# A change to a kernel

A Trainium2 kernel in raw Bass. Each change is traced through the code before it is run; then its result is given, and at the end why.

## The inputs

From the reference program:

~~~python
kernel_name = 'mk_xattn_seq_d4_seqx_r8_1d9a0a'
~~~

The reference program's inputs, by name, type and shape:

~~~text
x: float32 [16, 128, 256]
ctx_2048: float32 [16, 128, 256]
mask_1x1xSxS2_fc1: float32 [1, 1, 128, 128]
mask_Bx1xSxS2_ff1: float32 [16, 1, 128, 128]
L0_xattn_ln1_s: float32 [256]
L0_xattn_ln1_b: float32 [256]
L0_xattn_w_qkv: float32 [256, 768]
L0_xattn_b_qkv: float32 [768]
L0_xattn_w_ao: float32 [256, 256]
L0_xattn_b_ao: float32 [256]
L0_xattn_ln2_s: float32 [256]
L0_xattn_ln2_b: float32 [256]
L0_xattn_w_q: float32 [256, 256]
L0_xattn_b_q: float32 [256]
L0_xattn_w_kv: float32 [256, 512]
L0_xattn_b_kv: float32 [512]
L0_xattn_w_co: float32 [256, 256]
L0_xattn_b_co: float32 [256]
L0_xattn_ln3_s: float32 [256]
L0_xattn_ln3_b: float32 [256]
L0_xattn_w1: float32 [256, 1024]
L0_xattn_b1: float32 [1024]
L0_xattn_w2: float32 [1024, 256]
L0_xattn_b2: float32 [256]
L1_xattn_Wqkv0: float32 [3072, 128]
L1_xattn_Wqkv1: float32 [3072, 128]
L1_xattn_Winj0: float32 [3072, 128]
L1_xattn_Winj1: float32 [3072, 128]
L1_xattn_Wo: float32 [128, 1024]
L1_xattn_bo: float32 [128]
L1_xattn_r_w_bias: float32 [16, 64]
L2_xattn_Wq: float32 [16, 128]
L2_xattn_bq: float32 [16]
L2_xattn_Wk: float32 [16, 128]
L2_xattn_bk: float32 [16]
L2_xattn_Wv: float32 [128, 128]
L2_xattn_bv: float32 [128]
L3_xattn_theta_w: float32 [64, 128]
L3_xattn_theta_b: float32 [64]
L3_xattn_phi_w: float32 [64, 128]
L3_xattn_phi_b: float32 [64]
L3_xattn_g_w: float32 [64, 128]
L3_xattn_g_b: float32 [64]
L3_xattn_w_w: float32 [128, 64]
L3_xattn_w_b: float32 [128]
L3_xattn_bn_gamma: float32 [128]
L3_xattn_bn_beta: float32 [128]
L3_xattn_bn_mean: float32 [128]
L3_xattn_bn_var: float32 [128]
~~~

## The kernel

This version passes the check below. Parts that the changes do not touch are left out, as marked.

~~~python
from contextlib import ExitStack
import numpy as np
import concourse.bass as bass
from concourse import mybir
F32 = mybir.dt.float32
F32R = mybir.dt.float32r
ALU = mybir.AluOpType
ACT = mybir.ActivationFunctionType
AX = mybir.AxisListType
P = 128
B = 16
D = 256
# ... lines 13 to 16 left out
QUAD = 4
F0 = 1024
H1, HD1 = 16, 64
NQ = H1 * HD1
BANK = 512
class Event:
    def __init__(self, ctx, nc, name, per, unit=1, credit=1):
        self.sem = ctx.enter_context(nc.semaphore(name))
        self.per, self.unit, self.credit = per * unit, unit, credit
    def at(self, i, k=0):
        return self.sem, (i + 1) * self.per + (k + 1) * self.unit
class Banks:
# ... lines 29 to 35 left out
    def psum(self, name):
# ... lines 37 to 43 left out
    def out(self, name, i):
        j, k = self.place[name]
        return self.out_ev[j].at(i, k)
    def fills(self, name):
        return self.full_ev[self.place[name][0]].sem
# ... lines 49 to 57 left out
ROWS = {n: k * D for k, n in enumerate(("bv0", "bao", "bcv", "bco", "b2", "bvpg"))}
def program(nc, x, ctx_in, ctxT, smask, cmask, cols_in, rows_in, wqkv_in, wao_in, wq_in, wkv_in, wco_in,
            w1_in, w2_in, wz_in, wi_in, wo_in, wqk2_in, wvpg_in, theta_in, ww_in, out, dbg=None, phases="ABC"):
    with ExitStack() as ctx:
        def sb(name, shape, c=ctx):
            return c.enter_context(nc.sbuf_tensor(name, shape, F32))
        psum = ctx.enter_context(nc.psum_tensor("psum", [P, 8, BANK], F32))
# ... lines 65 to 96 left out
def layer0(nc, v):
    (psum, xs, ident, mean_w, cols, half_neg, col) = (v[n] for n in (
        "psum", "xs", "ident", "mean_w", "cols", "half_neg", "col"))
# ... lines 100 to 102 left out
    NB = 2
    TOK = NB * P
    R0 = B // NB
    U = NB * H0 // QUAD
    STEPS = 2 * U
    RE = 8
    PAIR_ROWS = 2 * HD0
    RH = 2
    with ExitStack() as ctx:
        def sb(name, shape):
            return ctx.enter_context(nc.sbuf_tensor(name, shape, F32))
        def sem(name):
            return ctx.enter_context(nc.semaphore(name))
        events = []
        def event(name, per, unit=1, credit=1):
            e = Event(ctx, nc, name, per, unit, credit)
            events.append(e)
            return e
# ... lines 121 to 125 left out
        rows = sb("rows", [P, ROWS["bvpg"]])
# ... lines 127 to 142 left out
        neg_max = sb("neg_max", [P, RE, QUAD])
# ... lines 144 to 161 left out
        score_bank = [psum[:, j, :] for j in range(QUAD)]
        turn_bank = psum[:, 4, :]
        pv_bank = psum[:, 5, :]
# ... lines 165 to 182 left out
        def out(name, i):
            bank, k = PLACE[name]
            return lin_out[bank].at(i - OFF[name], k)
# ... lines 186 to 211 left out
        scores_done, scores_mul, scores_add, max_done, exp_done, turned, probsT_done = (
            event(n, STEPS, credit=3) for n in (
                "scores_done", "scores_mul", "scores_add", "max_done", "exp_done", "turned", "probsT_done"))
        sums_done, pv_done, z_inverted, heads_out = (event(n, STEPS // QUAD, credit=3) for n in (
            "sums_done", "pv_done", "z_inverted", "heads_out"))
        (w_cols, w_rows, w_qkv, w_ao, w_kv, w_q, w_co, w_1, w_2, w_mask) = (
            sem(f"weights_in_{n}") for n in ("cols", "rows", "qkv", "ao", "kv", "q", "co", "1", "2", "mask"))
# ... lines 219 to 233 left out
        def pair(j, g, off):
# ... lines 235 to 252 left out
        def of_pair(event, i, p, a, u, per=1):
# ... lines 254 to 272 left out
        def _(sp):
# ... lines 274 to 306 left out
            sp.dma_start(rows[:, :], v["rows_in"][0:ROWS["bvpg"]].partition_broadcast(P)).then_inc(w_rows, 16)
# ... lines 308 to 400 left out
        def _(pe):
# ... lines 402 to 481 left out
            def scores(a, i, u, ri, n):
# ... lines 483 to 487 left out
                for h in range(QUAD):
                    half, t = divmod(h, 2)
                    for j in range(QUAD):
                        rows = slice(j * PAIR_ROWS, (j + 1) * PAIR_ROWS)
# ... lines 492 to 496 left out
            def turn(a, i, u, ri, n):
                pe.wait_ge(*exp_done.at(ri, n))
                pe.wait_ge(*probsT_done.at(ri, n - 1))
                for h in range(QUAD):
                    last = nc.tensor.transpose(turn_bank[:, h * P:(h + 1) * P],
                                               ring_e[:, n % RE, h * P:(h + 1) * P], ident[:, :])
                last.then_inc(turned.sem, 1)
# ... lines 504 to 514 left out
            def times_v(a, i, u, ri, n):
# ... lines 516 to 527 left out
                last.then_inc(pv_done.sem, 1)
# ... lines 529 to 578 left out
        def _(act):
# ... lines 580 to 616 left out
            def exponentials(a, i, u, ri, n):
                act.wait_ge(*max_done.at(ri, n))
                for h in range(QUAD):
                    e = ring_e[:, n % RE, h * P:(h + 1) * P]
                    last = nc.scalar.activation(e, e, ACT.Exp, bias=neg_max[:, n % RE, h:h + 1])
                last.then_inc(exp_done.sem, 1)
            def copy_turned(a, i, u, ri, n):
                act.wait_ge(*turned.at(ri, n))
                if n % QUAD == 0:
                    act.wait_ge(*pv_done.at(ri, n // QUAD - RE // QUAD))
                    act.wait_ge(*sums_done.at(ri, n // QUAD - RE // QUAD))
                nc.scalar.copy(ring_t[:, n % RE, :], turn_bank).then_inc(probsT_done.sem, 1)
            def early_rounding():
                act.wait_ge(l1_weights_in, 64)
                act.wait_ge(first_u_in, 16)
                for k in range(2):
                    for n, raw in enumerate(raws):
                        nc.scalar.copy(first_hi[:, n, 2 * k:2 * k + 2, :], early(raw)[k]).then_inc(early_hi, 1)
                    nc.scalar.copy(zu[0][:, k, :, :, :], early_inputs(k)).then_inc(early_zu_hi, 1)
# ... lines 636 to 691 left out
        def _(dve):
# ... lines 693 to 712 left out
            def spread_values(i, g, name, a, bias):
# ... lines 714 to 716 left out
                wait_of(dve, of_pair(pv_done, i - 1, g - 1, a, U - 1, QUAD))
# ... lines 718 to 746 left out
            def output(i, g, b):
                name = f"y{b}"
                dve.wait_ge(*full(name, i))
                if b == 0:
                    dve.wait_ge(*residual_biased[2].at(i))
                read_out(name, nc.vector.scalar_tensor_tensor(
                    out=xs[:, bass.ds(i * NB + b, 1), :].rearrange("p a d -> p (a d)"), in0=lin(name)[:, 0:D],
                    scalar=0.5, in1=x_mlp[:, b, :], op0=ALU.mult, op1=ALU.add), g)
            def multiply(a, i, u, ri, n):
# ... lines 756 to 760 left out
                dve.wait_ge(*turned.at(ri, n - RE))
                nc.vector.tensor_tensor(e, score_bank[n % QUAD].rearrange("p (h k) -> p h k", h=QUAD), mul, ALU.mult)\
                    .then_inc(scores_mul.sem, 1)
            def maxima(a, i, u, ri, n):
                dve.wait_ge(*scores_add.at(ri, n))
                nc.vector.tensor_reduce(neg_max[:, n % RE, :], ring_e[:, n % RE, :].rearrange("p (h k) -> p h k", h=QUAD),
                                        AX.X, ALU.max, negate=True).then_inc(max_done.sem, 1)
            def invert(a, i, u, ri, n):
                dve.wait_ge(*sums_done.at(ri, n // QUAD))
                dve.wait_ge(*pv_done.at(ri, n // QUAD))
                nc.vector.reciprocal(z_inv[:, :], pv_bank[:, 2 * P:4 * P]).then_inc(z_inverted.sem, 1)
            def divide(a, i, u, ri, n):
                b = u // QUAD
                dve.wait_ge(*pv_done.at(ri, n // QUAD))
# ... lines 775 to 884 left out
class Turns:
# ... lines 886 to 890 left out
    def psum(self, key):
        return self.banks[self.place[key][0]]
    def first(self, key):
# ... lines 894 to 901 left out
    def out(self, key, i=0):
        j, k = self.place[key]
        return self.out_sem[j], k + 1
    def fills(self, key):
        return self.full_sem[self.place[key][0]]
# ... lines 907 to 911 left out
def third_stage(nc, v, ctx, late, joins):
    (psum, xs, ident, half_neg, col) = (v[n] for n in ("psum", "xs", "ident", "half_neg", "col"))
# ... lines 914 to 917 left out
    prob, pT, x2, x2b, fin, vpg = (late[n] for n in ("l2_prob", "l2_pT", "x2", "x2b", "fin", "vpg"))
    def sb(name, shape):
        return ctx.enter_context(nc.sbuf_tensor(name, shape, F32))
    def sem(name):
        return ctx.enter_context(nc.semaphore("l2_" + name))
# ... lines 923 to 933 left out
    neg_max = sb("l2_neg_max", [P, 2, 2, 2])
    z_sum = sb("l2_z_sum", [P, 2, 2, 2])
    z_inv = sb("l2_z_inv", [P, 2, 2, 2])
    score_bank = [[psum[:, 2 * k + b, :] for b in range(2)] for k in range(2)]
# ... lines 938 to 952 left out
    work = Turns(ctx, nc, "l2_work", order, [psum[:, 6 + j, :] for j in range(2)])
# ... lines 954 to 957 left out
    copied = [sem(f"pT{b}_copied") for b in range(2)]
# ... lines 959 to 964 left out
        at = 2 * (n % 2) + b
# ... lines 966 to 990 left out
    def gpsimd(pool):
        def scale_and_shift():
            pool.tensor_scalar(bn[:, 0:1], col("bn_var"), EPS, None, ALU.add).then_inc(bn_step, 1)
            pool.tensor_tensor(bn[:, 3:4], col("w_b"), col("bn_mean"), ALU.subtract).then_inc(bn_step, 1)
# ... lines 995 to 1016 left out
    def tensor(pe):
        mm = nc.tensor.matmul
# ... lines 1019 to 1025 left out
        def queries_keys(i):
# ... lines 1027 to 1030 left out
            if i == ROUNDS - 1:
                pe.wait_ge(*work.out(("inv1",)))
                pe.wait_ge(*work.out(("inv0",)))
# ... lines 1034 to 1038 left out
            last.then_inc(work.fills(("qk", i)), 1)
        def values(n, b):
# ... lines 1041 to 1045 left out
            last.then_inc(work.fills(key), 1)
        def scores(n):
# ... lines 1048 to 1051 left out
            else:
                for b in range(2):
                    pe.wait_ge(copied[b], n - 1)
# ... lines 1055 to 1061 left out
        def thetas(n):
# ... lines 1063 to 1066 left out
            last.then_inc(work.fills(("t", n)), 1)
        def gram(n):
# ... lines 1069 to 1075 left out
            last.then_inc(work.fills(("g", n)), 1)
        def turn(n):
            for b in range(2):
                pe.wait_ge(probs_done, 2 * n + b + 1)
                for qt in range(2):
                    for kt in range(2):
                        last = nc.tensor.transpose(
                            score_bank[n % 2][b][:, kt * D + qt * P:kt * D + (qt + 1) * P],
                            prob[:, n % 2, b, qt * D + kt * P:qt * D + (kt + 1) * P], ident[:, :])
                last.then_inc(turned, 1)
# ... lines 1086 to 1091 left out
        def times_v(n):
            for b in range(2):
                pe.wait_ge(copied[b], n + 1)
            if n == 0:
                pe.wait_ge(*joins["product_free"])
# ... lines 1097 to 1102 left out
            last.then_inc(pv_done, 1)
        def heads(n):
# ... lines 1105 to 1108 left out
            last.then_inc(work.fills(("h", n)), 1)
# ... lines 1110 to 1129 left out
    def scalar(act):
# ... lines 1131 to 1138 left out
        def exponentials(n, b):
            act.wait_ge(max_done, 2 * n + b + 1)
            if n >= 2:
                act.wait_ge(turned, 2 * (n - 2) + b + 1)
# ... lines 1143 to 1147 left out
            last.then_inc(exp_done, 1)
# ... lines 1149 to 1160 left out
        def turned_out(n):
            act.wait_ge(turned, 2 * n + 1)
            if n > 0:
                act.wait_ge(pv_done, n)
            nc.scalar.copy(pT[:, 0, :], score_bank[n % 2][0]).then_inc(copied[0], 1)
        def read_heads(n):
# ... lines 1167 to 1169 left out
            nc.scalar.copy(hw[:, :], work.psum(("h", n))[:, 0:P]).then_inc(work.reads(("h", n)), 1)
# ... lines 1171 to 1185 left out
    def vector(dve):
        def maxima(n, b):
            dve.wait_ge(scores_done, 2 * n + b + 1)
            nc.vector.tensor_reduce(neg_max[:, n % 2, b, :],
                                    score_bank[n % 2][b].rearrange("p (t c) -> p t c", t=2), AX.X,
                                    ALU.max, negate=True).then_inc(max_done, 1)
        def inverse_sums(n, b):
            dve.wait_ge(exp_done, 2 * n + b + 1)
            if n >= 2:
                dve.wait_ge(probs_done, 2 * (n - 2) + b + 1)
            nc.vector.reciprocal(z_inv[:, n % 2, b, :], z_sum[:, n % 2, b, :]).then_inc(z_inv_done, 1)
        def turned_out(n):
            dve.wait_ge(turned, 2 * n + 2)
            if n > 0:
                dve.wait_ge(pv_done, n)
            nc.vector.tensor_copy(pT[:, 1, :], score_bank[n % 2][1]).then_inc(copied[1], 1)
# ... lines 1202 to 1209 left out
        def add_x(n):
            dve.wait_ge(pv_done, n + 1)
# ... lines 1212 to 1215 left out
        def output(n):
            if n == 0:
                dve.wait_ge(bn_step, 6)
            dve.wait_ge(maps_done, n + 1)
            dve.wait_ge(x2_biased, n + 1)
            if n >= 2:
                dve.wait_ge(out_written[n % 2], 16 * (n // 2))
            nc.vector.scalar_tensor_tensor(out=fin[:, n % 2, :, :], in0=last_map, scalar=bn[:, 2:3],
                                           in1=x2b[:, n % 2, :, :], op0=ALU.mult, op1=ALU.add).then_inc(out_made, 1)
# ... lines 1225 to 1241 left out
        def end():
            output(HALVES - 1)
        return maxima, inverse_sums, read_values, step, end
    return work, HALVES, sync, gpsimd, tensor, scalar, vector
def layers123(nc, v):
    (sb_, psum, xs, ident, mean_w, half_neg, col) = (v[n] for n in (
        "sb", "psum", "xs", "ident", "mean_w", "half_neg", "col"))
    (wz0_raw, wz1_raw, wi0_raw, wi1_raw, wzl0, wzl1, wil0, wil1, zu, first_hi) = (v[n] for n in (
        "wz0_raw", "wz1_raw", "wi0_raw", "wi1_raw", "wzl0", "wzl1", "wil0", "wil1", "zu", "first_hi"))
    NB = 2
# ... lines 1252 to 1259 stand in the diff
            return ctx.enter_context(nc.sbuf_tensor(name, shape, dt))
        def sem(name):
            return ctx.enter_context(nc.semaphore(name))
        events = []
        def event(name, per, unit=1):
            e = Event(ctx, nc, "l1_" + name, per, unit)
            events.append(e)
            return e
# ... lines 1268 to 1272 left out
        def high(name, tenants):
            with ExitStack() as later:
                for n, *shape in tenants:
                    late[n] = later.enter_context(nc.sbuf_tensor(n, [P, *shape], F32))
            return sb(name, [P, 3 * NQ], F32R)
        wo_raw, wol = place("wol", [P, PAIRS, P])
# ... lines 1279 to 1289 stand in the diff
        neg_max = sb("l1_neg_max", [P, RE, 2, 2])
        z_sum = sb("l1_z_sum", [P, RE, 2, 2])
        z_inv = sb("l1_z_inv", [P, RE, 2, 2])
# ... lines 1293 to 1301 stand in the diff
        tensors = ((wz[0][0], wz[1][0], wz0_raw), (wz[0][1], wz[1][1], wz1_raw),
                   (wi[0][0], wi[1][0], wi0_raw), (wi[0][1], wi[1][1], wi1_raw))
        def part(w, n):
            if PARTS[n][0] == "v":
                return w[:, 2 * NQ + int(PARTS[n][1]) * D:2 * NQ + (int(PARTS[n][1]) + 1) * D]
            at = int(PARTS[n][2]) * P
# ... lines 1308 to 1316 left out
                    else w[:, at:at + D]
            at = "qk".index(name[0]) * NQ + int(name[1]) * P
            return first_hi[:, 2 * s + c, "qk".index(name[0]), :] if (wp, name[1]) == (0, "0") else w[:, at:at + P]
        wo_hi, wo_lo, wo_in_place = (w[:, :, :].rearrange("p h o -> p (h o)") for w in (*wo, wo_raw))
# ... lines 1321 to 1330 stand in the diff
        split = [n for n in made if n[0] in "qk"]
        work = Banks(ctx, nc, "l1_work", names, [psum[:, 6 + j, :] for j in range(2)])
        events += work.full_ev + work.out_ev
        work_hi = event("work_hi", len(split))
        u_in = event("u_in", 1, 16)
        zu_hi = event("zu_hi", 2)
        zu_lo = event("zu_lo", 2)
# ... lines 1338 to 1355 stand in the diff
            for n in FILLS[t]:
                if n[-1] != "+":
                    found.append((n, i))
                elif not last:
                    found.append((n[:-1], i + 1))
            return found
# ... lines 1362 to 1371 stand in the diff
            tail(R1)
        block = ctx.enter_context(nc.Block())
        @block.sync
        def _(sp):
# ... lines 1376 to 1386 left out
        def _(pool):
            def norm(i, t, h):
                pool.wait_ge(*z_inv_done.at(i, 2 * t + h))
                e = prob[:, t % RE, h, :].rearrange("p (t c) -> p t c", t=2)
                pool.tensor_tensor(e, e, z_inv[:, t % RE, h, :].unsqueeze(2).broadcast_to([P, 2, D]), ALU.mult)\
                    .then_inc(probs_done.sem, 1)
# ... lines 1393 to 1395 left out
                pool.tensor_tensor(rstd[:, :], var_eps[:, :], half_neg[:, 0:4], ALU.pow).then_inc(rstd_done.sem, 1)
            def rest_part(n):
                for m, (hi, lo, raw) in enumerate(tensors[2:4]):
                    pool.wait_ge(hi_made, len(tensors) * n + m + 3)
# ... lines 1400 to 1411 stand in the diff
                norms3(0)
                for n in range(HALVES):
                    if n + 1 < HALVES:
                        norms3(n + 1)
                    if n == 1:
                        inverse_std(i, ("var",), work3)
                    bias3(n)
            for n in range(AT_ONCE):
                rest_part(n)
            pool.wait_ge(wo_hi_made, 1)
            pool.tensor_tensor(wo_lo, wo_in_place, wo_hi.bitcast(F32), ALU.subtract).then_inc(wo_lo_made, 1)
            rounds(pool, body, tail)
        @block.tensor
        def _(pe):
            mm = nc.tensor.matmul
            def project(i, name):
# ... lines 1428 to 1433 left out
                for c in range(2):
                    o = ps[:, c * D:(c + 1) * D]
                    for s in range(2):
                        for wp, xp in ((0, 0), (0, 1), (1, 0)):
                            flags = {"start": (s, wp, xp) == (0, 0, 0), "stop": (s, wp, xp) == (1, 1, 0)}
                            w = columns(s, wp, c, name)
                            if name[0] in "qk":
                                last = mm(o, w, zu[xp][:, s, c, :, :].rearrange("p b l -> p (b l)"), **flags)
# ... lines 1442 to 1487 stand in the diff
                    last = mm(wo_bank, wo[wp][:, pair, :], aT[ap][:, pair % 2, :, :].rearrange("p b d -> p (b d)"),
                              start=(pair, wp, ap) == (0, 0, 0), stop=(pair, wp, ap) == (PAIRS - 1, 1, 0))
                last.then_inc(wo_done.sem, 1)
            queries_keys3, values3, scores3, step3, end3 = tensor3(pe)
            def mean(i, name, bank=work):
                pe.wait_ge(*bank.free(name, i))
                pe.wait_ge(*y_done.at(i))
                mm(bank.psum(name), mean_w[:, :], y[:, :, :].rearrange("p b d -> p (b d)"),
                   start=True, stop=True).then_inc(bank.fills(name), 1)
            def variance(i, name, bank=work):
                pe.wait_ge(*bank.free(name, i))
                pe.wait_ge(*squared.at(i))
                for j in range(4):
                    last = mm(bank.psum(name)[:, j:j + 1], ysq[:, j // 2, j % 2 * P:(j % 2 + 1) * P],
                              mean_w[:, 0:1], start=True, stop=True)
                last.then_inc(bank.fills(name), 1)
            def spread(i, name, b, bank=work):
                pe.wait_ge(*bank.free(name, i))
                pe.wait_ge(*diagonal.at(i))
                for j in range(2):
# ... lines 1508 to 1545 stand in the diff
                    step3(n)
                    if n == 0:
                        mean(i, ("mean",), work3)
                    if n == 1:
                        variance(i, ("var",), work3)
                    if n == 2:
                        spread(i, ("inv0",), 0, work3)
                        spread(i, ("inv1",), 1, work3)
                end3()
            for name in AHEAD:
                project(0, name)
# ... lines 1557 to 1580 stand in the diff
                    nc.scalar.activation(tile_of(name)[0], work.psum(name), ACT.Identity,
                                         bias=col("rwb", int(name[1]))).then_inc(work_hi.sem, 1)
                else:
                    nc.scalar.activation(tile_of(name)[0], work.psum(name), ACT.Identity, scale=SCALE)\
                        .then_inc(work_hi.sem, 1)
            def round_z(i):
                if not isinstance(i, int) or i > 0:
                    act.wait_ge(*work.full("v3b1", i - 1))
                nc.scalar.copy(zu[0][:, 0, :, :, :], xs[:, bass.ds(i * NB, NB), :].rearrange(
                    "p b (c l) -> p c b l", c=2)).then_inc(zu_hi.sem, 1)
            def round_u(i):
                act.wait_ge(*u_in.at(i - 1))
                nc.scalar.copy(zu[0][:, 1, :, :, :], ub[:, :, :].rearrange("p b (c l) -> p c b l", c=2))\
                    .then_inc(zu_hi.sem, 1)
            def round_part(n):
# ... lines 1596 to 1623 stand in the diff
                end3()
            round_part(0)
            for name in AHEAD[:2]:
                round_work(0, name)
            for n in range(1, AT_ONCE):
                round_part(n)
            act.wait_ge(wo_in, 16)
            nc.scalar.copy(wo_hi, wo_in_place).then_inc(wo_hi_made, 1)
# ... lines 1632 to 1654 stand in the diff
                    nc.vector.tensor_copy(tile_of(name), work.psum(name)).then_inc(work.reads(name), 1)
                    return
                dve.wait_ge(*work_hi.at(i, split.index(name)))
                hi, lo = tile_of(name)
                if name[0] == "q":
                    nc.vector.scalar_tensor_tensor(out=lo, in0=work.psum(name), scalar=col("rwb", int(name[1])),
                                                   in1=hi.bitcast(F32), op0=ALU.add, op1=ALU.subtract)\
                        .then_inc(work.reads(name), 1)
                else:
                    nc.vector.scalar_tensor_tensor(out=lo, in0=work.psum(name), scalar=SCALE, in1=hi.bitcast(F32),
                                                   op0=ALU.mult, op1=ALU.subtract).then_inc(work.reads(name), 1)
# ... lines 1666 to 1670 left out
            def rest_u(i):
                dve.wait_ge(*zu_hi.at(i, 1))
                nc.vector.tensor_tensor(zu[1][:, 1, :, :, :], ub[:, :, :].rearrange("p b (c l) -> p c b l", c=2),
                                        zu[0][:, 1, :, :, :].bitcast(F32), ALU.subtract).then_inc(zu_lo.sem, 1)
            def residual(i):
                dve.wait_ge(*wo_done.at(i - 1, PAIRS - 1))
# ... lines 1677 to 1681 left out
                last.then_inc(y_done.sem, 1)
            maxima3, inverse_sums3, read_values3, step3, end3 = vector3(dve)
            def centre(i, name, bank=work):
                dve.wait_ge(*bank.full(name, i))
                yy = y[:, :, :].rearrange("p b d -> p (b d)")
                nc.vector.tensor_tensor(yy, yy, bank.psum(name), ALU.subtract).then_inc(bank.reads(name), 1)
                dve.wait_ge(*bank.out(name, i))
                nc.vector.tensor_tensor(ysq[:, :, :], y[:, :, :], y[:, :, :], ALU.mult).then_inc(squared.sem, 1)
            def read_variance(i, name, bank=work):
                dve.wait_ge(*bank.full(name, i))
                nc.vector.tensor_scalar(var_eps[:, :], bank.psum(name)[:, 0:4], EPS, None, ALU.add)\
                    .then_inc(bank.reads(name), 1)
# ... lines 1694 to 1699 left out
            def output(i, name, b, first=False, bank=work):
                dve.wait_ge(*bank.full(name, i))
                ps = bank.psum(name)[:, 0:D]
                to = y[:, b, :] if first else xs[:, bass.ds((i - 1) * NB + b, 1), :].rearrange("p a d -> p (a d)")
                nc.vector.tensor_tensor(to, y[:, b, :], ps, ALU.mult).then_inc(bank.reads(name), 1)
            def rest_part(n):
                for m, (hi, lo, raw) in enumerate(tensors[0:2]):
# ... lines 1707 to 1753 stand in the diff
                for n in range(HALVES):
                    step3(n)
                    if n == 0:
                        centre(i, ("mean",), work3)
                    if n == 1:
                        read_variance(i, ("var",), work3)
                    if n == 2:
                        make_diagonal(i)
                        output(i, ("inv0",), 0, bank=work3)
# ... lines 1763 to 1772 left out
def layout(inputs):
# ... lines 1774 to 1785 left out
    for name, (at, n) in COLS.items():
# ... lines 1787 to 1790 left out
    rows = np.concatenate([L0("b_qkv")[2 * D:], L0("b_ao"), L0("b_kv")[D:], L0("b_co"), L0("b2"),
# ... lines 1792 to 1817 left out
~~~

## The check

Each version is built for the chip and then run in the instruction-level simulator with its race detector on. The run must end, and the outputs must be finite and agree with the reference within bounds. A version can fail by a data race, a semaphore race, a deadlock, NaN or inf, wrong values, a read of memory that it has not written, or a refusal by the build. The simulator fills memory that was never written with NaN and refuses most reads of bytes that still belong to an earlier tile.

## Change 1, to the kernel above

~~~diff
--- before.py
+++ after.py
@@ -1252,8 +1252,7 @@
     R1 = B // NB
     PAIRS = H1 // 2
     STEPS = PAIRS * NB
-    RE = 2
-    L_T, L_V, L_W = 1, 2, 4
+    RE = 4
     SCALE = HD1 ** -0.5
     with ExitStack() as ctx:
         def sb(name, shape, dt=F32):
@@ -1279,11 +1278,11 @@
         wz = [[high(f"wzh{c}", LATE_3[c]) for c in range(2)], [wzl0, wzl1]]
         wi = [[high(f"wih{c}", LATE_3[2 + c]) for c in range(2)], [wil0, wil1]]
         wo = [sb("woh", [P, PAIRS, P], F32R), wol]
-        q = [sb(f"q{p}", [P, 2, 2, NB, P], F32R) for p in ("h", "l")]
-        k = [sb(f"k{p}", [P, 2, 2, NB, P], F32R) for p in ("h", "l")]
+        q = [sb(f"q{p}", [P, 2, NB, P], F32R) for p in ("h", "l")]
+        k = [sb(f"k{p}", [P, 2, NB, P], F32R) for p in ("h", "l")]
         vs = sb("vs", [P, 2, NB, 2, 4 * HD1])
         prob = sb("prob", [P, RE, 2, BANK])
-        pT = sb("pT", [P, 2, BANK])
+        pT = sb("pT", [P, NB, 2, BANK])
         aT = [sb(f"aT{p}", [P, 2, NB, D], F32R) for p in ("h", "l")]
         ub = v["ub"]
         y, ysq = (sb(f"l1_{n}", [P, NB, D]) for n in ("y", "ysq"))
@@ -1293,9 +1292,8 @@
         var_eps = sb("l1_var_eps", [P, 4])
         rstd = sb("l1_rstd", [P, 4])
         diag = ysq[:, :, :].rearrange("p b (h c) -> p (b h) c", h=2)
-        score_bank = [psum[:, j, :] for j in range(2)]
-        turn_bank = [psum[:, 2 + j, :] for j in range(2)]
-        pv_bank = psum[:, 4, 0:D]
+        score_bank = [[psum[:, 2 * b + h, :] for h in range(2)] for b in range(NB)]
+        pv_bank = psum[:, 4, :]
         wo_bank = psum[:, 5, :]
         PARTS = ["qk1", "qk2", "v1", "qk3", "qk4", "v2", "qk5", "qk6", "v3", "qk7"]
         AT_ONCE = 2
@@ -1321,10 +1319,10 @@
         wo_in = sem("l1_wo_in")
         hi_made, z_lo_made, i_lo_made, wo_hi_made, wo_lo_made = (sem(n) for n in (
             "weights_hi_made", "z_weights_lo_made", "i_weights_lo_made", "wo_hi_made", "wo_lo_made"))
-        FILLS = [("q1", "k1"), ("v0b1", "q2"), ("k2",), ("v1b0", "q3"), ("k3", "v1b1"), ("q4", "mean"), ("k4",),
-                 ("v2b0", "q5", "var"), ("k5",), ("v2b1", "q6"), ("k6", "v3b0"), ("q7", "k7"), ("v3b1", "inv0"),
-                 ("inv1",), ("q0+", "k0+"), ("v0b0+",)]
-        T_Y, T_CENTRE, T_READ, T_DIAG, T_ZU = 2, 6, 8, 9, 13
+        FILLS = [("q1", "k1", "v0b1"), ("q2", "k2", "v1b0"), ("q3", "k3", "v1b1", "mean"),
+                 ("q4", "k4", "v2b0", "var"), ("q5", "k5", "v2b1"), ("q6", "k6", "v3b0", "inv0"),
+                 ("q7", "k7", "inv1", "v3b1"), ("q0+", "k0+", "v0b0+")]
+        T_Y, T_READ, T_DIAG, T_ZU = 1, 3, 4, 6
         AHEAD = ["q0", "k0", "v0b0"]
         names = AHEAD + [n for fills in FILLS for n in fills if n[-1] != "+"]
         made = [n for n in names if n[0] in "qkv" and n != "var"]
@@ -1338,18 +1336,17 @@
         scores_done, max_done, exp_done, z_inv_done, probs_done, turned = (event(n, 2 * STEPS) for n in (
             "scores_done", "max_done", "exp_done", "z_inv_done", "probs_done", "turned"))
         copied = [event(f"pT{h}_copied", STEPS) for h in range(2)]
-        pv_done = event("pv_done", STEPS)
-        aT_hi = event("aT_hi", STEPS)
-        aT_lo = event("aT_lo", STEPS)
+        pv_done = event("pv_done", PAIRS)
+        aT_hi = event("aT_hi", PAIRS)
+        aT_lo = event("aT_lo", PAIRS)
         wo_done = event("wo_done", PAIRS)
         y_done = event("y_done", 1)
         centred = event("centred", 1)
         squared = event("squared", 1)
         rstd_done = event("rstd_done", 1)
         diagonal = event("diagonal", 1)
-        joins = {"work_free": [work.out(n, R1 - 1) for n in ("inv0", "inv1")], "product_free": y_done.at(R1),
-                 "scores_free": ((exp_done.at(R1 - 1, 2 * STEPS - 1),),
-                                 tuple(copied[h].at(R1 - 1, STEPS - 1) for h in range(2)))}
+        joins = {"work_free": [work.out(n, R1 - 1) for n in names[-2:]], "product_free": y_done.at(R1),
+                 "scores_free": tuple(tuple(copied[h].at(R1 - 1, STEPS - NB + b) for h in range(2)) for b in range(NB))}
         work3, HALVES, sync3, gpsimd3, tensor3, scalar3, vector3 = third_stage(nc, v, ctx, late, joins)
         def fills(i, t, last):
             found = []
@@ -1362,10 +1359,11 @@
         def is_made(name):
             return name in made
         def tile_of(name):
-            slot = int(name[1]) % 2
             if name[0] == "v":
-                return vs[:, slot, int(name[3]), :, :].rearrange("p c f -> p (c f)")
-            return [w[:, slot, :, :, :].rearrange("p c b l -> p (c b l)") for w in (q if name[0] == "q" else k)]
+                return vs[:, int(name[1]) % 2, int(name[3]), :, :].rearrange("p c f -> p (c f)")
+            return [w[:, :, :, :].rearrange("p c b l -> p (c b l)") for w in (q if name[0] == "q" else k)]
+        def behind(i, n, by):
+            return (i, n - by) if n >= by else (i - 1, n - by + PAIRS)
         def rounds(eng, body, tail):
             for i in range(R1):
                 body(i, first=i == 0, last=i == R1 - 1)
@@ -1400,12 +1398,14 @@
                     pool.tensor_tensor(part(lo, n), part(raw, n), part(hi, n).bitcast(F32), ALU.subtract)\
                         .then_inc(i_lo_made, 1)
             def body(i, first, last):
-                for t in range(STEPS):
-                    for h in range(2):
-                        norm(i, t, h)
-                    if first and t < len(PARTS) - AT_ONCE:
-                        rest_part(t + AT_ONCE)
-                    if t == T_READ:
+                for n in range(PAIRS):
+                    for b in range(NB):
+                        for h in range(2):
+                            norm(i, NB * n + b, h)
+                        t = NB * n + b
+                        if first and t < len(PARTS) - AT_ONCE:
+                            rest_part(t + AT_ONCE)
+                    if n == T_READ:
                         inverse_std(i, "var")
             def tail(i):
                 scale_and_shift()
@@ -1442,46 +1442,51 @@
                             else:
                                 last = mm(o, zu[xp][:, s, c, int(name[3]), :], w, **flags)
                 last.then_inc(work.fills(name), 1)
-            def scores(i, t):
-                pair, b = divmod(t, NB)
+            def scores(i, n, b):
                 if b == 0:
-                    pe.wait_ge(*work.out(f"q{pair}", i))
-                    pe.wait_ge(*work.out(f"k{pair}", i))
-                pe.wait_ge(*exp_done.at(i, 2 * t - 1))
+                    pe.wait_ge(*work.out(f"q{n}", i))
+                    pe.wait_ge(*work.out(f"k{n}", i))
+                for h in range(2):
+                    pe.wait_ge(*copied[h].at(i, NB * (n - 2) + b))
                 for qt in range(2):
                     for qp, kp in ((0, 0), (0, 1), (1, 0)):
                         for h in range(2):
                             rows = slice(h * HD1, (h + 1) * HD1)
-                            last = mm(score_bank[h][:, qt * D:(qt + 1) * D], q[qp][rows, pair % 2, qt, b, :],
-                                      k[kp][rows, pair % 2, :, b, :], start=(qp, kp) == (0, 0),
-                                      stop=(qp, kp) == (1, 0))
+                            last = mm(score_bank[b][h][:, qt * D:(qt + 1) * D], q[qp][rows, qt, b, :],
+                                      k[kp][rows, :, b, :], start=(qp, kp) == (0, 0), stop=(qp, kp) == (1, 0))
                             if (qt, qp, kp) == (1, 1, 0):
                                 last.then_inc(scores_done.sem, 1)
-            def turn(i, t):
+            def turn(i, n, b):
+                t = NB * n + b
                 for h in range(2):
                     pe.wait_ge(*probs_done.at(i, 2 * t + h))
-                    pe.wait_ge(*copied[h].at(i, t - 1))
+                    if (i, n) == (R1 - 1, PAIRS - 1):
+                        pe.wait_ge(*copied[h].at(i, t - NB))
+                    else:
+                        pe.wait_ge(*exp_done.at(i, 2 * (t + NB) + h))
                     for qt in range(2):
                         for kt in range(2):
-                            last = nc.tensor.transpose(turn_bank[h][:, kt * D + qt * P:kt * D + (qt + 1) * P],
+                            last = nc.tensor.transpose(score_bank[b][h][:, kt * D + qt * P:kt * D + (qt + 1) * P],
                                                        prob[:, t % RE, h, qt * D + kt * P:qt * D + (kt + 1) * P],
                                                        ident[:, :])
                     last.then_inc(turned.sem, 1)
-            def times_v(i, t):
-                pair, b = divmod(t, NB)
-                if t % 4 < 2:
-                    pe.wait_ge(*work.out(f"v{pair // 2}b{b}", i))
-                for h in range(2):
-                    pe.wait_ge(*copied[h].at(i, t))
-                pe.wait_ge(*aT_lo.at(i, t - 1))
-                for kt in range(2):
+            def times_v(i, n):
+                if n % 2 == 0:
+                    for b in range(NB):
+                        pe.wait_ge(*work.out(f"v{n // 2}b{b}", i))
+                pe.wait_ge(*aT_lo.at(i, n - 1))
+                for b in range(NB):
                     for h in range(2):
-                        at = (2 * (pair % 2) + h) * HD1
-                        last = mm(pv_bank[h * HD1:(h + 1) * HD1, :], vs[:, pair // 2 % 2, b, kt, at:at + HD1],
-                                  pT[:, h, kt * D:(kt + 1) * D], start=kt == 0, stop=kt == 1)
+                        pe.wait_ge(*copied[h].at(i, NB * n + b))
+                    for kt in range(2):
+                        for h in range(2):
+                            at = (2 * (n % 2) + h) * HD1
+                            last = mm(pv_bank[h * HD1:(h + 1) * HD1, b * D:(b + 1) * D],
+                                      vs[:, n // 2 % 2, b, kt, at:at + HD1], pT[:, b, h, kt * D:(kt + 1) * D],
+                                      start=kt == 0, stop=kt == 1)
                 last.then_inc(pv_done.sem, 1)
             def times_wo(i, pair):
-                pe.wait_ge(*aT_lo.at(i, NB * pair + NB - 1))
+                pe.wait_ge(*aT_lo.at(i, pair))
                 if pair == 0:
                     pe.wait_ge(*y_done.at(i))
                 for wp, ap in ((0, 0), (0, 1), (1, 0)):
@@ -1508,38 +1513,46 @@
                     last = mm(bank.psum(name)[:, j * P:(j + 1) * P], mean_w[:, :],
                               diag[:, 2 * b + j, :], start=True, stop=True)
                 last.then_inc(bank.fills(name), 1)
+            def fill(found):
+                for name, r in found:
+                    if is_made(name):
+                        project(r, name)
+                    elif name == "mean":
+                        mean(r, name)
+                    elif name == "var":
+                        variance(r, name)
+                    else:
+                        spread(r, name, int(name[3]))
             def body(i, first, last):
-                for t in range(STEPS):
-                    scores(i, t)
-                    if t >= L_V or not first:
-                        times_v(i, t - L_V)
-                    if t >= L_T or not first:
-                        turn(i, t - L_T)
-                    if first and t == L_W:
+                for n in range(PAIRS):
+                    f = fills(i, n, last)
+                    scores(i, n, 0)
+                    scores(i, n, 1)
+                    if n >= 2 or not first:
+                        times_v(*behind(i, n, 2))
+                    fill(f[0:1])
+                    fill(f[1:2])
+                    if n >= 1 or not first:
+                        turn(*behind(i, n, 1), 0)
+                    if first and n == 2:
                         pe.wait_ge(wo_lo_made, 1)
-                    if t % 2 == 0 and (t >= L_W or not first):
-                        times_wo(i, (t - L_W) // 2) if t >= L_W else times_wo(i - 1, (t - L_W) // 2 + PAIRS)
-                    for name, r in fills(i, t, last):
-                        if is_made(name):
-                            project(r, name)
-                        elif name == "mean":
-                            mean(r, name)
-                        elif name == "var":
-                            variance(r, name)
-                        else:
-                            spread(r, name, int(name[3]))
-                    if last and t == STEPS - 2:
-                        queries_keys3(0)
-                    if last and t == STEPS - 1:
-                        values3(0, 0)
-                        values3(0, 1)
+                    if n >= 2 or not first:
+                        times_wo(*behind(i, n, 2))
+                    fill(f[2:])
+                    if n >= 1 or not first:
+                        turn(*behind(i, n, 1), 1)
+                if last:
+                    queries_keys3(0)
+                    values3(0, 0)
+                    values3(0, 1)
             def tail(i):
-                times_v(i - 1, STEPS - 2)
-                turn(i - 1, STEPS - 1)
+                times_v(i - 1, PAIRS - 2)
+                turn(i - 1, PAIRS - 1, 0)
+                turn(i - 1, PAIRS - 1, 1)
                 times_wo(i - 1, PAIRS - 2)
                 scores3(0)
                 values3(1, 0)
-                times_v(i - 1, STEPS - 1)
+                times_v(i - 1, PAIRS - 1)
                 values3(1, 1)
                 times_wo(i - 1, PAIRS - 1)
                 for n in range(HALVES):
@@ -1557,24 +1570,24 @@
             rounds(pe, body, tail)
         @block.scalar
         def _(act):
-            def exponentials(i, t, h):
+            def exponentials(i, n, b, h):
+                t = NB * n + b
                 act.wait_ge(*max_done.at(i, 2 * t + h))
                 act.wait_ge(*turned.at(i, 2 * (t - RE) + h))
                 for qt in range(2):
                     last = nc.scalar.activation(prob[:, t % RE, h, qt * D:(qt + 1) * D],
-                                                score_bank[h][:, qt * D:(qt + 1) * D], ACT.Exp,
+                                                score_bank[b][h][:, qt * D:(qt + 1) * D], ACT.Exp,
                                                 bias=neg_max[:, t % RE, h, qt:qt + 1],
                                                 accum_out=z_sum[:, t % RE, h, qt:qt + 1])
                 last.then_inc(exp_done.sem, 1)
-            def copy_turned(i, t):
-                act.wait_ge(*turned.at(i, 2 * t))
-                act.wait_ge(*pv_done.at(i, t - 1))
-                nc.scalar.copy(pT[:, 0, :], turn_bank[0]).then_inc(copied[0].sem, 1)
-            def round_heads(i, t):
-                pair, b = divmod(t, NB)
-                act.wait_ge(*pv_done.at(i, t))
-                act.wait_ge(*wo_done.at(i, pair - 2))
-                nc.scalar.copy(aT[0][:, pair % 2, b, :], pv_bank).then_inc(aT_hi.sem, 1)
+            def copy_turned(i, n, b):
+                act.wait_ge(*turned.at(i, 2 * (NB * n + b)))
+                act.wait_ge(*pv_done.at(i, n - 1))
+                nc.scalar.copy(pT[:, b, 0, :], score_bank[b][0]).then_inc(copied[0].sem, 1)
+            def round_heads(i, n):
+                act.wait_ge(*pv_done.at(i, n))
+                act.wait_ge(*wo_done.at(i, n - 2))
+                nc.scalar.copy(aT[0][:, n % 2, :, :].rearrange("p b d -> p (b d)"), pv_bank).then_inc(aT_hi.sem, 1)
             def round_work(i, name):
                 act.wait_ge(*work.full(name, i))
                 if name[0] == "q":
@@ -1596,28 +1609,37 @@
                 for hi, lo, raw in tensors:
                     nc.scalar.copy(part(hi, n), part(raw, n)).then_inc(hi_made, 1)
             def body(i, first, last):
-                for t in range(STEPS):
-                    exponentials(i, t, 0)
-                    exponentials(i, t, 1)
-                    if t >= L_T or not first:
-                        copy_turned(i, t - L_T)
-                    if t >= L_V or not first:
-                        round_heads(i, t - L_V)
-                    if t == T_ZU and not last:
+                for n in range(PAIRS):
+                    f = fills(i, n, last)
+                    exponentials(i, n, 0, 0)
+                    exponentials(i, n, 0, 1)
+                    if n >= 2 or not first:
+                        round_heads(*behind(i, n, 2))
+                    if f:
+                        round_work(f[0][1], f[0][0])
+                    exponentials(i, n, 1, 0)
+                    if f:
+                        round_work(f[1][1], f[1][0])
+                    if n >= 1 or not first:
+                        copy_turned(*behind(i, n, 1), 0)
+                    exponentials(i, n, 1, 1)
+                    if n >= 1 or not first:
+                        copy_turned(*behind(i, n, 1), 1)
+                    if n == T_ZU and not last:
                         round_z(i + 1)
                         round_u(i + 1)
-                    for name, r in fills(i, t, last):
-                        if name in split:
-                            round_work(r, name)
-                    if first and t + AT_ONCE < len(PARTS):
-                        round_part(t + AT_ONCE)
+                    if first:
+                        for m in range(NB * n, NB * n + NB):
+                            if m + AT_ONCE < len(PARTS):
+                                round_part(m + AT_ONCE)
             read_queries_keys3, exponentials3, step3, end3 = scalar3(act)
             def tail(i):
                 read_queries_keys3(0)
-                round_heads(i - 1, STEPS - 2)
-                copy_turned(i - 1, STEPS - 1)
+                round_heads(i - 1, PAIRS - 2)
+                copy_turned(i - 1, PAIRS - 1, 0)
+                copy_turned(i - 1, PAIRS - 1, 1)
                 exponentials3(0, 0)
-                round_heads(i - 1, STEPS - 1)
+                round_heads(i - 1, PAIRS - 1)
                 exponentials3(0, 1)
                 for n in range(HALVES):
                     step3(n)
@@ -1632,23 +1654,24 @@
             rounds(act, body, tail)
         @block.vector
         def _(dve):
-            def maxima(i, t, h):
+            def maxima(i, n, b, h):
+                t = NB * n + b
                 dve.wait_ge(*scores_done.at(i, 2 * t + h))
-                nc.vector.tensor_reduce(neg_max[:, t % RE, h, :], score_bank[h].rearrange("p (t c) -> p t c", t=2),
+                nc.vector.tensor_reduce(neg_max[:, t % RE, h, :], score_bank[b][h].rearrange("p (t c) -> p t c", t=2),
                                         AX.X, ALU.max, negate=True).then_inc(max_done.sem, 1)
-            def inverse_sums(i, t, h):
+            def inverse_sums(i, n, b, h):
+                t = NB * n + b
                 dve.wait_ge(*exp_done.at(i, 2 * t + h))
                 dve.wait_ge(*probs_done.at(i, 2 * (t - RE) + h))
                 nc.vector.reciprocal(z_inv[:, t % RE, h, :], z_sum[:, t % RE, h, :]).then_inc(z_inv_done.sem, 1)
-            def copy_turned(i, t):
-                dve.wait_ge(*turned.at(i, 2 * t + 1))
-                dve.wait_ge(*pv_done.at(i, t - 1))
-                nc.vector.tensor_copy(pT[:, 1, :], turn_bank[1]).then_inc(copied[1].sem, 1)
-            def rest_heads(i, t):
-                pair, b = divmod(t, NB)
-                dve.wait_ge(*aT_hi.at(i, t))
-                nc.vector.tensor_tensor(aT[1][:, pair % 2, b, :], pv_bank, aT[0][:, pair % 2, b, :].bitcast(F32),
-                                        ALU.subtract).then_inc(aT_lo.sem, 1)
+            def copy_turned(i, n, b):
+                dve.wait_ge(*turned.at(i, 2 * (NB * n + b) + 1))
+                dve.wait_ge(*pv_done.at(i, n - 1))
+                nc.vector.tensor_copy(pT[:, b, 1, :], score_bank[b][1]).then_inc(copied[1].sem, 1)
+            def rest_heads(i, n):
+                dve.wait_ge(*aT_hi.at(i, n))
+                hi, lo = (w[:, n % 2, :, :].rearrange("p b d -> p (b d)") for w in aT)
+                nc.vector.tensor_tensor(lo, pv_bank, hi.bitcast(F32), ALU.subtract).then_inc(aT_lo.sem, 1)
             def rest_work(i, name):
                 if name[0] == "v":
                     dve.wait_ge(*work.full(name, i))
@@ -1707,47 +1730,61 @@
                     dve.wait_ge(hi_made, len(tensors) * n + m + 1)
                     nc.vector.tensor_tensor(part(lo, n), part(raw, n), part(hi, n).bitcast(F32), ALU.subtract)\
                         .then_inc(z_lo_made, 1)
+            def rests(found, first):
+                for name, r in found:
+                    if is_made(name):
+                        rest_work(r, name)
+                    elif name == "mean":
+                        centre(r, name)
+                    elif name == "var":
+                        read_variance(r, name)
+                    else:
+                        output(r, name, int(name[3]), first)
             def body(i, first, last):
-                for t in range(STEPS):
-                    maxima(i, t, 0)
-                    maxima(i, t, 1)
-                    if first and 0 < t <= len(PARTS) - AT_ONCE:
-                        rest_part(t - 1 + AT_ONCE)
-                    if t >= L_T or not first:
-                        copy_turned(i, t - L_T)
-                    inverse_sums(i, t, 0)
-                    inverse_sums(i, t, 1)
-                    if t >= L_V or not first:
-                        rest_heads(i, t - L_V)
-                    if t == T_Y:
+                for n in range(PAIRS):
+                    f = fills(i, n, last)
+                    maxima(i, n, 0, 0)
+                    maxima(i, n, 0, 1)
+                    maxima(i, n, 1, 0)
+                    maxima(i, n, 1, 1)
+                    inverse_sums(i, n, 0, 0)
+                    inverse_sums(i, n, 0, 1)
+                    if n >= 2 or not first:
+                        rest_heads(*behind(i, n, 2))
+                    rests(f[0:1], first)
+                    if n >= 1 or not first:
+                        copy_turned(*behind(i, n, 1), 0)
+                    inverse_sums(i, n, 1, 0)
+                    rests(f[1:2], first)
+                    inverse_sums(i, n, 1, 1)
+                    if n >= 1 or not first:
+                        copy_turned(*behind(i, n, 1), 1)
+                    rests(f[2:], first)
+                    if first:
+                        for m in range(NB * n, NB * n + NB):
+                            if 0 < m <= len(PARTS) - AT_ONCE:
+                                rest_part(m - 1 + AT_ONCE)
+                    if n == T_Y:
                         if first:
                             nc.vector.memset(y[:, :, :], 0.0).then_inc(y_done.sem, 1)
                         else:
                             residual(i)
-                    if t == T_ZU and not last:
+                    if n == T_ZU and not last:
                         rest_z(i + 1)
                         rest_u(i + 1)
-                    if t == T_DIAG:
+                    if n == T_DIAG:
                         make_diagonal(i)
-                    for name, r in fills(i, t, last):
-                        if is_made(name):
-                            rest_work(r, name)
-                        elif name == "mean":
-                            centre(r, name)
-                        elif name == "var":
-                            read_variance(r, name)
-                        else:
-                            output(r, name, int(name[3]), first)
             def tail(i):
+                rest_heads(i - 1, PAIRS - 2)
                 read_values3(0, 0)
-                rest_heads(i - 1, STEPS - 2)
-                copy_turned(i - 1, STEPS - 1)
+                copy_turned(i - 1, PAIRS - 1, 0)
                 read_values3(0, 1)
+                copy_turned(i - 1, PAIRS - 1, 1)
                 maxima3(0, 0)
                 maxima3(0, 1)
                 inverse_sums3(0, 0)
                 read_values3(1, 0)
-                rest_heads(i - 1, STEPS - 1)
+                rest_heads(i - 1, PAIRS - 1)
                 inverse_sums3(0, 1)
                 read_values3(1, 1)
                 residual(i)
~~~

### Trace

1. Hunks in order.
- Constants: `RE` 2 to 4; `L_T, L_V, L_W` go.
- Buffers: `q`, `k` lose their slot axis, `pT` gains a `b` axis, `prob` grows with `RE`.
- PSUM: `score_bank[b][h]` is bank 2b+h (0-3), `turn_bank` goes, `pv_bank` is all of bank 4.
- `FILLS` has 8 entries; `T_*` now count pairs.
- `pv_done`, `aT_hi`, `aT_lo` count `PAIRS`; the joins change.
- `tile_of` drops `slot`; `behind` is new.
- Bodies on Pool, PE, ACT, DVE run per pair n; DVE's tail is reordered.

2. Space per partition. `prob` goes 8 to 16 KiB and `pT` 4 to 8 KiB. `q` and `k` each drop from 8 to 4 KiB over h and l. The three [RE,2,2] statistics add 96 bytes together. The net is about +4 KiB. The total cannot be formed from the printed lines.

3. Credits. For `copied`, `at(i,k)` is (i+1)*per + k+1, with one period of credit. `copied[h].at(0, NB*(n-2)+b)` for n=0 is 13+b and for n=1 is 15+b; both are at most 16 and pass. For n=2 it is 17+b, the copy of pair 0. For i=1, n=0 it is 29+b, which is pair 6 of round 0. Those counts match.

4. Can `scores` and `turn` destroy each other in the shared bank? The order on bank (b,h) is scores(n), maxima, exp(n), turn(n-1), copy(n-1), scores(n+1). `turn(n-1,b)` waits `exp_done.at(i, 2 * (t + NB) + h)`, with t=2(n-1)+b: index 4n+2b+h, exactly exp(n,b,h). ACT issues exp in that index order. `scores(n+1,b)` waits both `copied[h]` of pair n-1. For pair 7 of round i the index is 32+2b+h, which lands on the next round's pair 0. For the last round the branch waits `copied[h].at(i, t - NB)`, step 12+b, whose turn already waited for exp(7,b,h). No two engines meet in a bank.

5. Is the single `q`/`k` overwritten too soon? `round_work` of q(n+1) waits `work.full`; PE issues `scores(i, n, 1)` before that projection. The Trainium skill's tensor-engine page states that matmuls start and complete in program order, so the fill's increment follows the score reads. DVE writes the low half after `work_hi`. For q0+ in n=7 the same holds behind scores(7,1). Closed by `act.wait_ge(*work.full(name, i))`.

6. `vs` slots. v2b0 (slot 0) is filled in n=3 as `f[2:]`, after `times_v` of pair 1 issued in that body. v3b0 in n=5 follows times_v(3). v0b0+ in n=7 follows times_v(5). Equally tight is v1b0 in n=1 of the next round: times_v(i-1,7) is issued earlier in the same body. Closed by PE order plus `work.full`.

7. `prob`, `neg_max`, `z_sum`, `z_inv` at t%4. exp(t) waits `turned` for t-4, which implies the norm, hence the reciprocal's read of `z_sum`. maxima(t) follows scores, which follow copied(t-4), so the old bias is consumed. The reciprocal waits `probs_done` of t-4. At i=1, t=0 the predecessor is t=12, turned in n=7 of round 0.

8. `pT`, `pv_bank`, `aT`. Both copies wait `pv_done.at(i, n - 1)`, incremented after both b. `times_v` waits `aT_lo.at(i, n - 1)`, so the bank has been read. Its b=1 `start` clears bits over b=0's columns of bank 4, but the b=0 groups have already stopped, and only bits are cleared. `round_heads` waits `wo_done.at(i, n - 2)` for aT slot n%2; `rest_heads` follows through `aT_hi`. The 512-column operands are contiguous and keep their dtypes.

9. Work banks. `names` has 3+3+3+4+4+3+4+4 = 28 entries. Issue order on PE (f[0], f[1], f[2:]) equals list order, as does DVE's `rests`. The body of `Banks` is left out; with alternation q(n+1) waits for the entry two back. Does n=2 lock? Mean (index 12) waits k3 (10), read on DVE after copy_turned(1,0); that turn is issued before `f[2:]`. v1b1 (11) waits q3 (9), read earlier. copy_turned(1,1) comes before the reads of v1b1 and mean, while PE issues turn(1,1) after filling both without needing those reads. No cycle.

10. Middle body n, cross-engine. ACT does exp(n,0,*), round_heads(n-2), q, exp(n,1,0), k, copy(n-1,0), exp(n,1,1), copy(n-1,1). PE's turn(n-1,0) needs exp(n,0,*) and norms of pair n-1; turn(n-1,1) needs exp(n,1,1), which ACT issues before its second copy. times_wo(n-2) needs rest_heads(n-2), which DVE issues before its first copy. It advances.

11. First-round weights. ACT rounds parts 2,3 / 4,5 / 6,7 / 8,9 at the ends of n=0..3. DVE makes 2 / 3,4 / 5,6 / 7,8 / 9 at the ends of n=0..4. Pool makes t+2 after each t. Uses: v1 (part 2) in n=1, qk3 (3) in n=2, qk4 and v2 (4,5) in n=3, qk5 (6) in n=4, qk6 and v3 (7,8) in n=5, qk7 (9) in n=6; all are later. Pool's rest_part(4) delays norm 3 until ACT ends n=1, but that end needs only turn(0,1), hence norm 1.

12. Normalisation. residual(i) at the end of n=1 waits wo_done(i-1,7), issued by PE inside n=1. times_wo(i,0) in n=2 waits `y_done`. Mean n=2, var n=3, Pool rstd at the end of n=3, diagonal at the end of n=4, inv0 n=5, inv1 n=6: each producer is issued earlier on its engine. `round_z(i+1)` at n=6 waits `work.full("v3b1", i - 1)` with its own index; v3b1 is now the last fill of n=6, so all reads of `zu` by the round have ended.

13. Joins. `names[-2:]` is inv1, v3b1, indices 26 and 27, the last tenants of the two work banks. DVE reads inv0 before v3b1, so waiting on v3b1 covers inv0 too. `scores_free[b]` holds copied of step 14+b for banks 2b, 2b+1, the third stage's pair k=b. The lines that consume it are left out; its outer nesting is unchanged.

14. Tail. PE: qk3, values3(0,0), values3(0,1), times_v(6). DVE now starts with rest_heads(6) before read_values3(0,0). If values3(0,1) needed that read, PE and DVE would lock. With two work banks in alternating order it instead takes the qk bank, read by ACT first in its tail through `read_queries_keys3(0)`. `Turns` placement is not printed, so this is only a residual doubt. Afterwards turn(7,*) feeds both copies, scores3(0) frees maxima3, values3(1,0) needs only read_values3(0,0), and rest_heads(7) follows times_v(7), which precedes values3(1,1).

15. Weighing. No printed line shows a race, lock or stale read. The riskiest new access is the transpose into a live score bank, closed by `pe.wait_ge(*exp_done.at(i, 2 * (t + NB) + h))`. The remaining doubts are the unprinted bank placement and the 4 KiB growth. The forecast is that it passes.

Verdict before the run: it passes the check (chance of passing: 82 in 100).

### Result

The version failed with a data race.

~~~text
PsumBankConflict: PSUM bank conflict (core 0): PE WRITE(psum) and the earlier Activation READ(psum) both use PSUM bank 3, partitions 0-31, and nothing orders them: the earlier instruction is Activation instruction #976 and engine PE is only synchronized with Activation instructions through #974.
Prior Instruction I-14309 : ACT Activation out=[dt.float32@prob_set+1792:[[4096, 128], [1, 256]], dt.float32@l1_z_sum_set+7:[[16, 128], [1, 1]]] in=[dt.float32@psum_set+1792:[[4096, 128], [1, 256]], dt.float32@l1_neg_max_set+7:[[16, 128], [1, 1]], 1, 0] func=ActivationFunctionType.Exp  update:S[l1_exp_done]++1
Current Instruction I-6476 :  PE Matmult out=[dt.float32@psum_set+1536:[[4096, 128], [1, 256]]] in=[dt.float32r@kh_set+32896:[[512, 64], [256, 2], [1, 128]], dt.float32r@qh_set+32896:[[512, 64], [1, 128]]] start_tensor_calc=True stop_tensor_calc=False tile_size=(64, 128) tile_position=(64, 0) 
~~~

## Trying a fix

PE's write is at `psum+1536`, bank 3 (b=1, h=1). ACT's earlier `Exp` writes `prob+1792` = 1024+512+256, so t%4=1, h=1, qt=1. It is pair 0 of round 0: `scores(0, 1, 1)` waits only `copied` 15 and 16, covered by the credit of 16, and body n=0 issues no `turn`. The k1 wait covers ACT through `round_work` of k1, evidently #974; ACT issues `exponentials(0, 0, 1, 1)` next, #975 and #976. Step 4's chain thus starts one pair late. The changed wait `copied[h].at(i, NB * (n - 2) + b)` set this off by replacing the old `exp_done` wait. A repair must order pair n's scores after pair n-1's exponentials; `scores` covers every b and h, and later pairs already have that order through `turn`.

~~~diff
--- before.py
+++ after.py
@@ -1449,4 +1449,5 @@
                 for h in range(2):
                     pe.wait_ge(*copied[h].at(i, NB * (n - 2) + b))
+                    pe.wait_ge(*exp_done.at(i, 2 * (NB * (n - 1) + b) + h))
                 for qt in range(2):
                     for qp, kp in ((0, 0), (0, 1), (1, 0)):
~~~

For i=0, n=1 the added counts are 33 to 36, above the credit of 32, so each bank is overwritten only after its exponentials, and hence after the maxima they waited for. At i=0, n=0 the counts are 29 to 32 and pass. Later waits are already implied, so they add no cycle and no space. What remains is the unprinted `Turns` placement in the tail, and faults beyond the first pairs that the early stop hid. Chance of passing: 85 in 100.

The patched version passed the check.

The run confirms that the added `exp_done` wait closes the race and that no further fault shows in the simulator; it was not run on a chip. It cures the fault: in round 0, n=1 it adds the missing order, and elsewhere it is met by the credit or repeats order that already held. The change stays whole. One count in the cause is off: "waits only `copied` 15 and 16" belongs to both b; `scores(0, 1, 1)` waits 16 for each h. The lines that raise the semaphores to their starting credit are left out; that the wait was already met is inferred from `at`, and the report, which finds no order between the two instructions, bears it out.

## Why change 1 failed

A wait that its initial credit already meets gives no order, so a reused bank needs some other order after its last reader in the first trips too, as banks 0 to 2 had here through the waits on q1 and k1. Before the change the direct wait `exp_done.at(i, 2 * t - 1)` gave this order in every step that reused the banks, and the transposes had banks of their own.

The Trainium skill's PSUM page says that a matmul write and a ScalarE read overlapping in one bank and quadrant raise PSUM_COLLISION and corrupt data, even at disjoint columns. A chip is exposed whenever the two overlap (not run).

The trace in hindsight. Step 3 computed the decisive number, "for n=1 is 15+b; both are at most 16 and pass", and took an already met wait as harmless. For n=0 nothing in this loop has used the banks yet; for n=1 they hold pair 0's scores.

Step 4 then listed the order with "turn(n-1), copy(n-1), scores(n+1)" and concluded "No two engines meet in a bank". That takes `turn(n-1)` to exist on every trip, which `if n >= 1 or not first` denies at n=0 of round 0. Step 15 rested on the same `exp_done` line, which does not execute there, so its "No printed line shows a race, lock or stale read" is false.

Walking that first trip and the next by hand shows the gap. At n=1 the waits on q1 and k1 are the only ones in `scores` that credit does not meet, and step 10's own list for ACT puts the k rounding before `exp(n,1,1)`.

To carry over. When a pipelined loop guards the reuse of a bank or buffer only through another step's wait, run the trips where that step is skipped: a wait met by initial credit orders nothing, so ask what else covers its last reader.
